# A change to a kernel

A Trainium2 kernel in raw Bass. Each change is traced through the code before it is run; then its result is given, and at the end why.

## The inputs

From the reference program:

~~~python
kernel_name = 'mk_adj_ffn_d1_adj_r2_9f2adb'
~~~

The reference program's inputs, by name, type and shape:

~~~text
x: float32 [2048, 512]
adj: float32 [2048, 2048]
L0_gnn_W_seq: float32 [512, 512]
L0_gnn_a1: float32 [32]
L0_gnn_a2: float32 [32]
L0_gnn_W_out: float32 [512, 512]
L0_gnn_b_out: float32 [512]
L0_ffn_proj: float32 [512, 16]
L0_ffn_C1: float32 [16, 256]
L0_ffn_Win1: float32 [513, 256]
L0_ffn_Wout1: float32 [2048, 256]
L0_ffn_C2: float32 [16, 256]
L0_ffn_Win2: float32 [2049, 256]
L0_ffn_Wout2: float32 [512, 256]
~~~

## The kernel

This version passes the check below. Parts that the changes do not touch are left out, as marked.

~~~python
from contextlib import ExitStack
import concourse.bass as bass
from concourse import mybir
F32 = mybir.dt.float32
F32R = mybir.dt.float32r
BF16 = mybir.dt.bfloat16
F8 = mybir.dt.float8e4
I8 = mybir.dt.int8
I32 = mybir.dt.int32
ALU = mybir.AluOpType
ACT = mybir.ActivationFunctionType
AX = mybir.AxisListType
P = 128
def gat_ffn(nc, x, adj_t, w_seq, a1, a2, w_out, b_out, proj, c1, win1, wout1_t, c2, win2, wout2_t, out):
    N, D = x.shape
    DH = a1.shape[0]
    H = D // DH
    T = N // P
    KD = D // P
    E, R = c1.shape
    KR = R // P
    O = win2.shape[0] - 1
    KO = O // P
    C = 4
    CT = N // C
    EPS = 1e-5
    EDGE = 8.0
    DV = DH + 1
    PART = 3
    SIDE = PART * DV
    GROUP = 4
    NG = T // GROUP
    RING = 2 * GROUP
    SIGNS = 4
    BANKS = 8
    Q_PER_BANK = T // BANKS
    SIGN_ON_DVE = (5, 13)
    POS_ON_POOL = (1, 3, 5, 7, 9, 11, 13, 15)
    act_tiles = [j for j in range(T) if j not in SIGN_ON_DVE]
    pos_dve_tiles = [j for j in range(T) if j not in POS_ON_POOL]
    N_ACT, N_DVE = len(act_tiles), len(SIGN_ON_DVE)
    N_POOL, N_PDVE = len(POS_ON_POOL), len(pos_dve_tiles)
    def up_to(tiles, j):
        return sum(k <= j for k in tiles)
    s1_dram = nc.dram_tensor("s1_rows", [H, N], F32, kind="Internal").ap()
    with ExitStack() as ctx:
        def sem(name):
            return ctx.enter_context(nc.semaphore(name))
        psum = [ctx.enter_context(nc.psum_tensor(f"bank{b}", [P, 512], F32)) for b in range(BANKS)]
        SBUF_FIRST, SBUF_END = 16512, 229344
        size_of = {F32: 4, F32R: 4, BF16: 2, I8: 1, I32: 4}
        at = [SBUF_FIRST]
        def place(name, shape, dt=F32, over=None):
            size = size_of[dt]
            for n in shape[1:]:
                size *= n
            size = -(-size // 32) * 32
            offset = at[0] if over is None else over
            if over is None:
                at[0] += size
            assert offset + size <= SBUF_END, (name, offset + size - SBUF_END)
            return nc.alloc_sbuf_tensor_at(name, shape, dt, offset=offset)
        ident = place("ident", [P, P])
        ROWS_AT = at[0]
# ... lines 65 to 67 left out
        SEQ_AT = at[0]
        seq = place("seq", [P, T, D])
        EDGES_AT = at[0]
# ... lines 71 to 76 left out
        SETUP_AT = at[0]
# ... lines 78 to 104 left out
        HALF = KR * CT
# ... lines 106 to 108 left out
        def z1_parts(c):
            first = 0 if isinstance(c, int) and c == 0 else 9 - 3 * c
            return [z1_eighths[:, bass.ds(first + part, 1), :].rearrange("p a n -> p (a n)") for part in range(2)]
        at[0] = SEQ_AT
        STAGE_AT = at[0]
        PIECE = 2 * D
        stage = [place(f"stage{i}", [P, PIECE]) for i in range(2)]
        W_OUT_AT = at[0]
# ... lines 117 to 139 left out
        c_hl = place("c_hl", [3 * E, 2, R], F32R)
# ... lines 141 to 148 left out
        WORK_AT = at[0]
# ... lines 150 to 156 left out
        ENT_TILES = (range(0, T // C), range(T // C, T))
        ENT_AT_BYTE = (ROWS_AT + 5 * 4 * HALF, WORK_AT + 4 * KR * CT)
# ... lines 159 to 166 left out
        HR = 4
        a_col = place("a_col", [P, T // C, 3 * E], F32, W_OUT_AT + 8 * KD * D + 4 * CT)
# ... lines 169 to 177 left out
        a_t = place("a_t", [3 * E, CT], F32R, W_OUT_AT + 8 * KD * D)
# ... lines 179 to 181 left out
        def flat_kn(a):
            return a.rearrange("p k n -> p (k n)")
        pieces = []
# ... lines 185 to 187 left out
        W_OUT_PIECES = len(pieces)
# ... lines 189 to 194 left out
        WOUT1_PIECES = len(pieces)
# ... lines 196 to 200 left out
        def stage_of(n):
            hi = pieces[n][1]
            return stage[n % 2][0:hi.shape[0], 0:hi.shape[1]]
        ONE = 1
# ... lines 205 to 233 left out
        vals_ready = sem("vals_ready")
        pe_passed_waits = sem("pe_passed_waits")
        sp_passed_waits = sem("sp_passed_waits")
        bank_free = sem("bank_free")
# ... lines 238 to 241 left out
        w_hi_ready = sem("w_hi_ready")
        w_lo_ready = sem("w_lo_ready")
        small_in = sem("small_in")
        small_ready = sem("small_ready")
        hq_in = [sem(f"hq_in{i}") for i in range(2)]
        h_turned = sem("h_turned")
        h_hi_ready = sem("h_hi_ready")
        h_lo_ready = sem("h_lo_ready")
        y_done = sem("y_done")
        y_low_ready = sem("y_low_ready")
        y_exp_ready = sem("y_exp_ready")
# ... lines 253 to 264 left out
        u_ready = sem("u_ready")
        z1_pre_done = sem("z1_pre_done")
        z1_pre_ready = sem("z1_pre_ready")
        k_ready = sem("k_ready")
        ent_step = sem("ent_step")
# ... lines 270 to 273 left out
        a_ready = sem("a_ready")
        a_col_ready = sem("a_col_ready")
        a_turned = sem("a_turned")
        a_t_ready = sem("a_t_ready")
        gate1_done = sem("gate1_done")
        gate2_done = sem("gate2_done")
        gate2_ready = sem("gate2_ready")
        z1_tmp_ready = sem("z1_tmp_ready")
        z1_hi_ready = sem("z1_hi_ready")
        z1_ready = sem("z1_ready")
# ... lines 284 to 288 left out
        z2_tmp_ready = sem("z2_tmp_ready")
# ... lines 290 to 296 left out
        TQ = T // 4
        block = ctx.enter_context(nc.Block())
        @block.sync
        def _(sp):
            for i in range(2):
                sp.sem_inc(out_saved[i], 16)
            for q in range(4):
                sp.dma_start(x_rows[:, q * TQ:(q + 1) * TQ, :], x_view[:, q * TQ:(q + 1) * TQ, :]).then_inc(x_in[q], 16)
# ... lines 305 to 309 left out
            with sp.Fori(1, T // 2) as tp:
                for i in range(2):
                    sp.wait_ge(edges_ready, 2 * tp + i - 1)
                    sp.sem_inc(sp_passed_waits)
                    sp.dma_start(adj_stage[:, i, :], adj_view[bass.ds(2 * tp + i, 1)].rearrange("a p n -> (a p) n"))\
                        .then_inc(adj_in[i], 16)
# ... lines 316 to 320 left out
            def load_s1(h, i):
                sp.dma_start(s1_bc[i][:], s1_dram[bass.ds(h, 1), :].rearrange("a n -> (a n)").partition_broadcast(P))\
                    .then_inc(s1_in[i], 16)
            load_s1(0, 0)
            load_s1(1, 1)
            with sp.Fori(1, H // 2) as hp:
                for i in range(2):
                    sp.wait_ge(neg_cut, SIGNS + T * (2 * hp + i - 1))
                    sp.sem_inc(sp_passed_waits)
                    load_s1(2 * hp + i, i)
            def load_piece(n):
                if n >= 2:
                    sp.wait_ge(w_lo_ready, n - 1)
                src, slot = pieces[n][0], stage_of(n)
                if len(src.shape) == 3:
                    slot = slot.rearrange("p (k n) -> p k n", k=src.shape[1])
                sp.dma_start(slot, src).then_inc(piece_in[n % 2], 16)
            sp.wait_ge(vals_ready, H)
            for n in range(W_OUT_PIECES):
                load_piece(n)
            sp.dma_start(proj_sb[:], proj.rearrange("(k p) n -> p k n", p=P)).then_inc(small_in, 16)
            for k in range(KR):
                sp.dma_start(bias1[:, k:k + 1], win1[D:D + 1, k * P:(k + 1) * P].rearrange("a p -> p a")).then_inc(small_in, 16)
                sp.dma_start(bias2[:, k:k + 1], win2[O:O + 1, k * P:(k + 1) * P].rearrange("a p -> p a")).then_inc(small_in, 16)
            sp.wait_ge(neg_cut, SIGNS + T * H)
            sp.wait_ge(pos_dve, N_PDVE * H)
            sp.wait_ge(pos_pool, N_POOL * H)
            for q in range(2):
                sp.dma_start(x2[:, q * TQ:(q + 1) * TQ, :], x_view[:, q * TQ:(q + 1) * TQ, :]).then_inc(x2_in[q], 16)
            sp.wait_ge(head_done, ONE + H)
            def load_hidden(tp):
                for i in range(2):
                    if tp > 0:
                        sp.wait_ge(h_turned, 2 * tp + i - 1)
                    sp.dma_start(hq[i][:], hidden[:, 2 * tp + i, :]).then_inc(hq_in[i], 16)
            load_hidden(0)
            for s in range(3):
                sp.dma_start(c_raw[s * E:(s + 1) * E, 0, :], c1).then_inc(small_in, 16)
                sp.dma_start(c_raw[s * E:(s + 1) * E, 1, :], c2).then_inc(small_in, 16)
            load_piece(W_OUT_PIECES)
            for tp in range(1, T // 2):
                load_hidden(tp)
                load_piece(W_OUT_PIECES + tp)
                if tp in (1, 2):
                    q = 1 + tp
                    sp.dma_start(x2[:, q * TQ:(q + 1) * TQ, :], x_view[:, q * TQ:(q + 1) * TQ, :]).then_inc(x2_in[q], 16)
            for n in range(W_OUT_PIECES + T // 2, len(pieces)):
                load_piece(n)
            with sp.Fori(0, T // 2) as tp:
                for i in range(2):
                    sp.wait_ge(o_ready, ONE + 2 * tp + i + 1)
                    sp.sem_inc(sp_passed_waits)
                    sp.dma_start(out_view[bass.ds(2 * tp + i, 1)].rearrange("a p n -> (a p) n"), out_rows[:, i, :])\
                        .then_inc(out_saved[i], 16)
            for i in range(2):
                sp.wait_ge(out_saved[i], 16 + 16 * T // 2)
        TPC = T // C
        SMALL_LOADS = 16 * (1 + 2 * KR + 6)
        FINAL_AT = {3: 0, 4: 1, 5: 2, 6: 3}
        GATE2_AT = {7: 0, 8: 1}
        TURN_A_AT = 9
        GATE1_AT = {11: 0, 13: 1}
        ENT_AT = (0, 2, 4, 6)
        ENT_ROOT_AT = (1, 5)
        @block.gpsimd
        def _(pool):
            pool.sem_inc(head_done, ONE)
            nc.gpsimd.memset(ident[:], 1.0).then_inc(ident_ready, 1)
            pool.wait_ge(ident_ready, 1)
            nc.gpsimd.affine_select(out=ident[:], in_=ident[:], compare_op=ALU.is_equal, fill=0.0, base=0,
                                    pattern=[[-1, P]], channel_multiplier=1).then_inc(ident_ready, 1)
            pool.wait_ge(smax_ready, 1)
            nc.gpsimd.partition_all_reduce(guard[:], smax[:], P, bass.bass_isa.ReduceOp.max).then_inc(guard_ready, 1)
            def cut_pos(h, j):
                if j not in POS_ON_POOL:
                    return
                if j % GROUP == min(k for k in POS_ON_POOL if k // GROUP == j // GROUP) % GROUP:
                    pool.wait_ge(bank_passed, BANKS * (NG * h + j // GROUP + 1))
                pool.wait_ge(neg_cut, SIGNS + T * h + j + 1)
                m = masks[j % RING]
                nc.gpsimd.tensor_tensor(m[:, 1, :].bitcast(I32), edges[:, j, :].bitcast(I32), m[:, 0, :].bitcast(I32),
                                        ALU.subtract).then_inc(pos_pool, 1)
            def combine(h):
                pool.wait_ge(scale_ready, h + 1)
                nc.gpsimd.tensor_tensor(scaled[:], sums[:, :, :, 0:DH], scale_n[:].unsqueeze(3).to_broadcast([P, T, 2, DH]),
                                        ALU.mult).then_inc(scaled_ready, 1)
                pool.wait_ge(scaled_ready, h + 1)
                nc.gpsimd.tensor_tensor(hidden[:, :, bass.ds(DH * h, DH)], scaled[:, :, 0, :], scaled[:, :, 1, :],
                                        ALU.add).then_inc(head_done, 1)
            def lo_piece(n):
                pool.wait_ge(w_hi_ready, n + 1)
                nc.gpsimd.tensor_tensor(pieces[n][2], stage_of(n), pieces[n][1].bitcast(F32), ALU.subtract)\
                    .then_inc(w_lo_ready, 1)
            def head(h, is_last):
                for j in range(GROUP, T):
                    cut_pos(h, j)
                if is_last:
                    for n in range(W_OUT_PIECES):
                        lo_piece(n)
                else:
                    for j in range(GROUP):
                        cut_pos(h + 1, j)
                    combine(h)
            pool.wait_ge(edges_ready, T)
            for j in range(GROUP):
                cut_pos(0, j)
            with pool.Fori(0, H - 1) as h:
                head(h, False)
            head(H - 1, True)
            nc.gpsimd.iota(k_int[:], pattern=[[1, E]], base=1, channel_multiplier=0).then_inc(k_ready, 1)
            for n in range(W_OUT_PIECES, len(pieces)):
                lo_piece(n)
            for c in range(C):
                pool.wait_ge(a_ready, min(c, 1) + 1)
                if c > 0:
                    pool.wait_ge(a_turned, c)
                nc.gpsimd.tensor_copy(a_col[:], a_all[:, c * TPC:(c + 1) * TPC, :].bitcast(F32)).then_inc(a_col_ready, 1)
        @block.scalar
        def _(act):
            act.sem_inc(seq_ready, ONE)
            act.sem_inc(gate2_ready, ONE)
            act.sem_inc(h_full_ready, ONE)
            act.wait_ge(dve_step, T + 1 + T)
            nc.scalar.activation(std[:], mean_var[:, :, 1], ACT.Sqrt).then_inc(std_ready, 1)
            def copy_xn_t(t, i):
                act.wait_ge(xn_turned, t + 1)
                act.wait_ge(proj_done, t + 1)
                nc.scalar.activation(xn_t[i][:].rearrange("p k n -> p (k n)"), psum[i][:, :], ACT.Copy).then_inc(xn_t_ready, 1)
            def adj_tile(tp, i):
                act.wait_ge(adj_in[i], 16 * tp + 16)
                nc.scalar.activation(edges[:, bass.ds(2 * tp + i, 1), :].rearrange("p a n -> p (a n)"), adj_stage[:, i, :],
                                     ACT.Copy, scale=EDGE).then_inc(edges_ready, 1)
            def evict_seq(t, i):
                act.wait_ge(proj_done, 2 + t + 1)
                nc.scalar.activation(seq[:, bass.ds(t, 1), :].rearrange("p a d -> p (a d)"), psum[2 + i][:, :], ACT.Copy)\
                    .then_inc(seq_ready, 1)
            copy_xn_t(0, 0)
# ... lines 458 to 472 left out
            def sign(h, i, j):
                if j in SIGN_ON_DVE:
                    return
                act.wait_ge(neg_cut, T * h + j + 1)
                nc.scalar.activation(signs[:, j % SIGNS, :], s1_bc[i][:], ACT.Sign,
                                     bias=s12[:, j, bass.ds(H + h, 1)]).then_inc(signs_act, 1)
            def wait_s1(hp, i):
                act.wait_ge(s1_in[i], 16 * hp + 16)
# ... lines 481 to 493 left out
            wait_s1(H // 2 - 1, 1)
            def hi_piece(n):
                act.wait_ge(piece_in[n % 2], 16 * (n // 2 + 1))
                nc.scalar.activation(pieces[n][1], stage_of(n), ACT.Copy).then_inc(w_hi_ready, 1)
            for j in range(T):
                sign(H - 1, 1, j)
                if j >= T - W_OUT_PIECES:
                    hi_piece(j - (T - W_OUT_PIECES))
            def copy_h_hi(t, i):
                act.wait_ge(h_turned, t + 1)
                act.wait_ge(y_done, t + 1)
                nc.scalar.activation(flat_kn(h_hi[i][:]), psum[i][:, :], ACT.Copy).then_inc(h_hi_ready, 1)
            def exp_y(t, i):
                act.wait_ge(y_done, 2 + t + 1)
                act.wait_ge(x2_ready, t + 1)
                nc.scalar.activation(y_exp[:, i, :], psum[2 + i][:, :], ACT.Relu, scale=-1.0).then_inc(y_low_ready, 1)
                act.wait_ge(y_low_ready, 2 + t + 1)
                nc.scalar.activation(y_exp[:, i, :], y_exp[:, i, :], ACT.Exp, scale=-1.0).then_inc(y_exp_ready, 1)
            def copy_xn2_hi(n, i, column):
                act.wait_ge(xn2_turned, 2 + n + 1)
                nc.scalar.activation(xn2_hi[:, :, bass.ds(column, P)], psum[4 + i][:, :].rearrange("p (k n) -> p k n", k=KD),
                                     ACT.Copy).then_inc(xn2_hi_ready, 1)
            def project_quarter(q):
                with act.Fori(q * TPC // 2, (q + 1) * TPC // 2 - (q == C - 1)) as tp:
                    for i in range(2):
                        t = 2 * tp + i
                        copy_h_hi(t + 1, 1 - i)
                        exp_y(t, i)
                        if q > 0:
                            copy_xn2_hi(t - TPC, i, P * (t - q * TPC))
                if q == C - 1:
                    copy_h_hi(T - 1, 1)
                    for i in range(2):
                        exp_y(T - 2 + i, i)
                        copy_xn2_hi(T - 2 + i - TPC, i, P * (TPC - 2 + i))
            def deviation(q):
                act.wait_ge(var2_ready, q + 1)
                ts = slice(q * TPC, (q + 1) * TPC)
                nc.scalar.activation(std2[:, ts], mean_var2[:, ts, 1], ACT.Sqrt).then_inc(std2_ready, 1)
            def norm_quarter(q):
                for t in range(TPC):
                    copy_xn2_hi(q * TPC + t, t % 2, t * P)
            def z1_pre_quarter(q):
                for k in range(KR):
                    if k == 1:
                        act.wait_ge(u_done, 2 * (q + 1))
                        nc.scalar.activation(u_sb[:, q * TPC:(q + 1) * TPC, :].rearrange("p t e -> p (t e)"),
                                             psum[7][:, 0:TPC * E], ACT.Copy).then_inc(u_ready, 1)
                    act.wait_ge(z1_pre_done, KR * q + k + 1)
                    nc.scalar.activation(z1_pre[:, q, k, :], psum[6][:, :], ACT.Copy).then_inc(z1_pre_ready, 1)
            def ent_root(part, which):
                if which == 0:
                    act.wait_ge(var_ready, part + 1)
                    nc.scalar.activation(col[part]["std"], col[part]["var"], ACT.Sqrt).then_inc(var_std_ready, 1)
                else:
                    act.wait_ge(delta_ready, part + 1)
                    nc.scalar.activation(ent[part]["root"][:], ent[part]["msq"][:], ACT.Sqrt).then_inc(root_ready, 1)
            act.sem_inc(y_low_ready, 2)
            copy_h_hi(0, 0)
            n = W_OUT_PIECES
            for q in range(C):
                if q > 1:
                    z1_pre_quarter(q - 2)
                project_quarter(q)
                deviation(q)
                if q == 2:
                    ent_root(0, 0)
                    ent_root(0, 1)
                for _ in range(2):
                    hi_piece(n)
                    n += 1
            z1_pre_quarter(C - 2)
            norm_quarter(C - 1)
            z1_pre_quarter(C - 1)
            while n < len(pieces):
                hi_piece(n)
                n += 1
            def copy_a_t(c):
                act.wait_ge(a_turned, c + 1)
                nc.scalar.activation(a_t[:], psum[0][0:3 * E, :], ACT.Copy).then_inc(a_t_ready, 1)
            def chunk(c, first, is_last):
                for o in range(KO):
                    n = KO * c + o
                    act.wait_ge(h_done, n + 1)
                    act.wait_ge(h_split, n + 1)
                    nc.scalar.activation(h_full[o % 2][:], psum[1 + o % 3][:, :], ACT.Gelu).then_inc(h_full_ready, 1)
                    if o in GATE2_AT:
                        k = GATE2_AT[o]
                        act.wait_ge(gate2_done, KR * c + k + 1)
                        if k == 0:
                            act.wait_ge(z2_tmp_ready, ONE + KR * c)
                        nc.scalar.activation(gate2[:, k, :], psum[0][:, :], ACT.Copy).then_inc(gate2_ready, 1)
                    if o == TURN_A_AT and not is_last:
                        copy_a_t(c + 1)
                    if first and o in ENT_ROOT_AT:
                        ent_root(1, ENT_ROOT_AT.index(o))
            copy_a_t(0)
            chunk(0, True, False)
            with act.Fori(1, C - 1) as c:
                chunk(c, False, False)
            chunk(C - 1, False, True)
        @block.vector
        def _(dve):
            dve.sem_inc(s12_ready, ONE)
            steps = [0]
            def step(instruction):
                steps[0] += 1
                instruction.then_inc(dve_step, 1)
                dve.wait_ge(dve_step, steps[0])
            for q in range(4):
                dve.wait_ge(x_in[q], 16)
                with dve.Fori(q * TQ, (q + 1) * TQ) as t:
                    nc.vector.bn_stats(stats[:, bass.ds(t, 1), :].rearrange("p a s -> p (a s)"),
                                       x_rows[:, bass.ds(t, 1), :].rearrange("p a s -> p (a s)")).then_inc(dve_step, 1)
            dve.wait_ge(dve_step, T)
# ... lines 609 to 625 left out
            def norm(t, i):
                nc.vector.tensor_scalar(xn[i][:], x_rows[:, bass.ds(t, 1), :].rearrange("p a s -> p (a s)"),
                                        mean_var[:, bass.ds(t, 1), 0:1].rearrange("p a s -> p (a s)"),
                                        rstd[:, bass.ds(t, 1)], ALU.subtract, ALU.mult).then_inc(xn_ready, 1)
            def evict_scores(t, i):
                dve.wait_ge(proj_done, 2 + t + 1)
                nc.vector.tensor_copy(s12[:, bass.ds(t, 1), :].rearrange("p a s -> p (a s)"), psum[4 + i][:, 0:2 * H])\
                    .then_inc(s12_ready, 1)
                nc.vector.tensor_copy(s1_t[:, bass.ds(P * t, P)], psum[6 + i][0:H, 0:P]).then_inc(s12_ready, 1)
# ... lines 635 to 653 left out
            SETUP_STEPS = steps[0]
            SPLIT, SCALE = 5, 3
# ... lines 656 to 673 left out
            def cut(h, i, j):
# ... lines 675 to 677 left out
                if j in SIGN_ON_DVE:
# ... lines 679 to 681 left out
                    dve.wait_ge(signs_dve, N_DVE * h + up_to(SIGN_ON_DVE, j))
                else:
                    dve.wait_ge(signs_act, N_ACT * h + up_to(act_tiles, j))
                nc.vector.tensor_tensor(m[:, 0, :].bitcast(I32), edges[:, j, :].bitcast(I32), g.bitcast(I32),
# ... lines 686 to 708 left out
            def wait_s1(hp, i):
                dve.wait_ge(s1_in[i], 16 * hp + 16)
            dve.sem_inc(neg_cut, SIGNS)
            dve.sem_inc(bank_free, BANKS)
            dve.wait_ge(weights_ready, 4)
            dve.wait_ge(seq_ready, ONE + T)
# ... lines 715 to 719 left out
            def head(h, hp_next, i, is_last):
                for j in range(GROUP, 2 * GROUP):
                    cut(h, i, j)
                if not is_last:
                    split_next(h, i)
                for j in range(2 * GROUP, T):
                    cut(h, i, j)
                if not is_last:
                    wait_s1(hp_next, 1 - i)
                    for j in range(GROUP):
                        cut(h + 1, 1 - i, j)
                empty_banks(h, SETUP_STEPS + SPLIT + (SPLIT + SCALE) * h + (0 if is_last else SPLIT))
            def split_next(h, i):
                dve.wait_ge(bank_passed, BANKS * (NG * h + 2))
                split_values(h + 1, 1 - i, SETUP_STEPS + SPLIT + (SPLIT + SCALE) * h)
# ... lines 735 to 745 left out
            dve.wait_ge(head_done, ONE + H)
            nc.vector.memset(ones[:].bitcast(F32), 1.0).then_inc(small_ready, 1)
            def small_parts():
                dve.wait_ge(small_in, SMALL_LOADS)
                nc.vector.tensor_copy(c_hl[:], c_raw[:]).then_inc(small_ready, 1)
                dve.wait_ge(small_ready, 2)
                nc.vector.tensor_tensor(c_hl[2 * E:3 * E], c_raw[2 * E:3 * E], c_hl[2 * E:3 * E].bitcast(F32), ALU.subtract)\
                    .then_inc(small_ready, 1)
            def cut_h_lo(t, i):
                dve.wait_ge(h_hi_ready, t + 1)
                nc.vector.tensor_tensor(flat_kn(h_lo[i][:]), psum[i][:, :], flat_kn(h_hi[i][:]).bitcast(F32), ALU.subtract)\
                    .then_inc(h_lo_ready, 1)
            def add_x(t, i):
                row = x2[:, bass.ds(t, 1), :].rearrange("p a s -> p (a s)")
                dve.wait_ge(y_low_ready, 2 + t + 1)
                dve.wait_ge(x2_ready, t + 1)
                nc.vector.scalar_tensor_tensor(out=x_plus[:, i, :], in0=psum[2 + i][:, :], scalar=0.0, in1=row,
                                               op0=ALU.max, op1=ALU.add).then_inc(x_plus_ready, 1)
                dve.wait_ge(y_exp_ready, t + 1)
                dve.wait_ge(x_plus_ready, 2 + t + 1)
                nc.vector.scalar_tensor_tensor(out=row, in0=y_exp[:, i, :], scalar=-1.0, in1=x_plus[:, i, :],
                                               op0=ALU.add, op1=ALU.add).then_inc(x2_ready, 1)
                dve.wait_ge(x2_ready, 2 + t + 1)
                nc.vector.bn_stats(stats2[:, bass.ds(t, 1), :].rearrange("p a s -> p (a s)"), row).then_inc(stats2_ready, 1)
            def norm(n, i):
                dve.wait_ge(xn2_turned, n + 1)
                nc.vector.tensor_scalar(xn2[i][:], x2[:, bass.ds(n, 1), :].rearrange("p a s -> p (a s)"),
                                        mean_var2[:, bass.ds(n, 1), 0:1].rearrange("p a s -> p (a s)"),
                                        rstd2[:, bass.ds(n, 1)], ALU.subtract, ALU.mult).then_inc(xn2_ready, 1)
            def cut_xn2_lo(n, i, column):
                dve.wait_ge(xn2_hi_ready, n + 1)
                nc.vector.tensor_tensor(
                    xn2_lo[:, :, bass.ds(column, P)], psum[4 + i][:, :].rearrange("p (k n) -> p k n", k=KD),
                    xn2_hi[:, :, bass.ds(column, P)].bitcast(F32), ALU.subtract)\
                    .then_inc(xn2_lo_ready, 1)
# ... lines 781 to 797 left out
            def moments(q):
                dve.wait_ge(stats2_ready, (q + 1) * TPC)
                for t in range(q * TPC, (q + 1) * TPC):
                    nc.vector.bn_aggr(mean_var2[:, t, :], stats2[:, t, :]).then_inc(mean_var2_ready, 1)
                dve.wait_ge(mean_var2_ready, (q + 1) * TPC)
                ts = slice(q * TPC, (q + 1) * TPC)
                nc.vector.tensor_scalar(mean_var2[:, ts, 1], mean_var2[:, ts, 1], EPS, None, ALU.add).then_inc(var2_ready, 1)
                dve.wait_ge(std2_ready, q + 1)
                nc.vector.reciprocal(rstd2[:, ts], std2[:, ts]).then_inc(rstd2_ready, 1)
                dve.wait_ge(rstd2_ready, q + 1)
            ent_steps = [0]
            def step(instruction):
                ent_steps[0] += 1
                instruction.then_inc(ent_step, 1)
                dve.wait_ge(ent_step, ent_steps[0])
            def over_e(a):
                return a.unsqueeze(2).to_broadcast([P, a.shape[1], E])
            def over_t(a, part):
                return a.unsqueeze(1).to_broadcast([P, len(ENT_TILES[part]), E])
            def views(part):
                e = {n: v[:] for n, v in ent[part].items()}
                return e, {n: v.rearrange("p t e -> p (t e)") for n, v in e.items()}, col[part]
            def ent_constants():
                dve.wait_ge(k_ready, 1)
                step(nc.vector.tensor_copy(k_row[:], k_int[:]))
                step(nc.vector.memset(keep[:], 1.0))
                step(nc.vector.reciprocal(inv_k[:], k_row[:]))
                step(nc.vector.memset(keep[:, :, 0:1], 0.0))
            def ent_norm(part):
                e, _, col = views(part)
                dve.wait_ge(u_ready, (1, C)[part])
                u = u_sb[:, ENT_TILES[part][0]:ENT_TILES[part][-1] + 1, :]
                step(nc.vector.tensor_reduce(col["sum"], u, AX.X, ALU.add))
                step(nc.vector.tensor_scalar(col["mean"], col["sum"], 1.0 / E, None, ALU.mult))
                step(nc.vector.tensor_tensor(e["z"], u, over_e(col["mean"]), ALU.subtract))
                step(nc.vector.tensor_tensor(e["sq"], e["z"], e["z"], ALU.mult))
                step(nc.vector.tensor_reduce(col["sum"], e["sq"], AX.X, ALU.add))
                nc.vector.tensor_scalar(col["var"], col["sum"], 1.0 / E, EPS, ALU.mult, ALU.add).then_inc(var_ready, 1)
            def ent_sort(part):
# ... lines 837 to 842 left out
                step(nc.vector.tensor_tensor(e["z"], e["z"], over_e(col["max"]), ALU.subtract))
                for t in range(len(ENT_TILES[part])):
                    i = nc.vector.max(e["sorted"][:, t, 0:8], e["z"][:, t, :])
                step(i)
                for t in range(len(ENT_TILES[part])):
                    i = nc.vector.match_replace(e["rest"][:, t, :], e["sorted"][:, t, 0:8], e["z"][:, t, :], -1e30)
                step(i)
                for t in range(len(ENT_TILES[part])):
                    i = nc.vector.max(e["sorted"][:, t, 8:16], e["rest"][:, t, :])
                step(i)
            def ent_delta(part):
                e, flat, col = views(part)
                step(nc.vector.tensor_tensor(e["sorted2"], e["sorted"], e["sorted"], ALU.mult))
                kf = keep[:, 0:len(ENT_TILES[part])].rearrange("p t e -> p (t e)")
                step(nc.vector.tensor_tensor_scan(flat["cum"], kf, flat["sorted"], 0.0, ALU.mult, ALU.add))
                step(nc.vector.tensor_tensor_scan(flat["cum2"], kf, flat["sorted2"], 0.0, ALU.mult, ALU.add))
                step(nc.vector.tensor_tensor(e["mean"], e["cum"], over_t(inv_k[:], part), ALU.mult))
                step(nc.vector.tensor_tensor(e["msq"], e["cum2"], over_t(inv_k[:], part), ALU.mult))
                step(nc.vector.tensor_tensor(e["cum"], e["mean"], e["mean"], ALU.mult))
                step(nc.vector.tensor_tensor(e["msq"], e["msq"], e["cum"], ALU.subtract))
                step(nc.vector.tensor_tensor(e["msq"], over_t(inv_k[:], part), e["msq"], ALU.subtract))
                nc.vector.tensor_scalar(e["msq"], e["msq"], 0.0, None, ALU.max).then_inc(delta_ready, 1)
            def ent_values(part):
# ... lines 866 to 879 left out
                nc.vector.tensor_tensor(a[:, :, E:2 * E], e["a"], a[:, :, 0:E].bitcast(F32), ALU.subtract).then_inc(a_ready, 1)
            dve.sem_inc(x_plus_ready, 2)
            dve.sem_inc(x2_ready, 2)
            cut_h_lo(0, 0)
            for q in range(C):
# ... lines 885 to 900 left out
            def start_z1(c, k):
                dve.wait_ge(gate1_done, KR * c + k + 1)
                nc.vector.scalar_tensor_tensor(out=z_tmp[:, k, :], in0=z1_pre[:, bass.ds(c, 1), k, :].rearrange("p a n -> p (a n)"),
                                               scalar=bias1[:, k:k + 1], in1=psum[0][:, :],
                                               op0=ALU.add, op1=ALU.mult).then_inc(z1_tmp_ready, 1)
            def split_z1(c):
                hi, lo = z1_parts(c)
                dve.wait_ge(z1_tmp_ready, KR * (c + 1))
                nc.vector.tensor_copy(hi, z_tmp[:].rearrange("p k n -> p (k n)")).then_inc(z1_hi_ready, 1)
                dve.wait_ge(z1_hi_ready, c + 1)
                nc.vector.tensor_tensor(lo, z_tmp[:].rearrange("p k n -> p (k n)"), hi.bitcast(F32), ALU.subtract).then_inc(z1_ready, 1)
            def start_z2(c):
                dve.wait_ge(gate2_ready, ONE + KR * (c + 1))
                dve.wait_ge(h_used, HR + KO * (c + 1))
                for k in range(KR):
                    nc.vector.scalar_tensor_tensor(out=z_tmp[:, k, :], in0=psum[4 + k][:, :], scalar=bias2[:, k:k + 1],
                                                   in1=gate2[:, k, :], op0=ALU.add, op1=ALU.mult).then_inc(z2_tmp_ready, 1)
            def split_z2(c):
                dve.wait_ge(z2_tmp_ready, ONE + KR * (c + 1))
                dve.wait_ge(o_done, ONE + TPC * c)
                nc.vector.tensor_copy(z2_hi[:], z_tmp[:]).then_inc(z2_hi_ready, 1)
                dve.wait_ge(z2_hi_ready, c + 1)
                nc.vector.tensor_tensor(z2_lo[:], z_tmp[:], z2_hi[:].bitcast(F32), ALU.subtract).then_inc(z2_ready, 1)
            def rows_out(c, t):
                n = TPC * c + t
                dve.wait_ge(o_done, ONE + n + 1)
                dve.wait_ge(out_saved[t % 2], 16 + 16 * ((TPC // 2) * c + t // 2))
                nc.vector.tensor_tensor(out_rows[:, t % 2, :], psum[6 + t % 2][:, :],
                                        x2[:, bass.ds(n, 1), :].rearrange("p a s -> p (a s)"), ALU.add).then_inc(o_ready, 1)
            def split_h(c, o):
                n = KO * c + o
                dve.wait_ge(h_full_ready, ONE + n + 1)
                dve.wait_ge(h_used, n + 1)
                nc.vector.tensor_copy(hr_hi[o % HR][:], h_full[o % 2][:]).then_inc(h_hi_cut, 1)
                dve.wait_ge(h_hi_cut, n + 1)
                nc.vector.tensor_tensor(hr_lo[o % HR][:], h_full[o % 2][:], hr_hi[o % HR][:].bitcast(F32), ALU.subtract)\
                    .then_inc(h_split, 1)
            def chunk(c, first, is_last):
                if not first:
                    dve.wait_ge(z1_ready, c + 1)
                    start_z2(c - 1)
                for o in range(KO):
                    split_h(c, o)
                    if o == 0 and not first:
                        split_z2(c - 1)
                    if o in FINAL_AT and not first:
                        rows_out(c - 1, FINAL_AT[o])
                    if first and o in ENT_AT:
                        (ent_norm, ent_sort, ent_delta, ent_values)[ENT_AT.index(o)](1)
                    if o in GATE1_AT and not is_last:
                        k = GATE1_AT[o]
                        if k == 0:
                            dve.wait_ge(z1_ready, c + 1)
                            if not first:
                                dve.wait_ge(z2_ready, c)
                        start_z1(c + 1, k)
                        if k == KR - 1:
                            split_z1(c + 1)
            dve.sem_inc(h_split, 2)
            dve.sem_inc(z2_tmp_ready, ONE)
            dve.sem_inc(o_ready, ONE)
            dve.wait_ge(z1_pre_ready, KR * C)
            for k in range(KR):
                start_z1(0, k)
            split_z1(0)
            chunk(0, True, False)
            with dve.Fori(1, C - 1) as c:
                chunk(c, False, False)
            chunk(C - 1, False, True)
            start_z2(C - 1)
            split_z2(C - 1)
            for t in range(TPC):
                rows_out(C - 1, t)
        @block.tensor
        def _(pe):
            mm = nc.tensor.matmul
            def turn_xn(t, i):
                pe.wait_ge(xn_ready, t + 1)
                for k in range(KD):
                    m = nc.tensor.transpose(psum[i][:, k * P:(k + 1) * P], xn[i][:, k * P:(k + 1) * P], ident[:])
                m.then_inc(xn_turned, 1)
            def project(t, i):
                pe.wait_ge(xn_t_ready, t + 1)
                for k in range(KD):
                    mm(psum[2 + i][:, :], xn_t[i][:, k, :], w_seq_sb[:, k, :], start=(k == 0), stop=(k == KD - 1))
                for k in range(KD):
                    mm(psum[4 + i][:, 0:2 * H], xn_t[i][:, k, :], wa[:, k, :], start=(k == 0), stop=(k == KD - 1))
                for k in range(KD):
                    m = mm(psum[6 + i][0:H, 0:P], wa[:, k, 0:H], xn_t[i][:, k, :], start=(k == 0), stop=(k == KD - 1))
                m.then_inc(proj_done, 1)
            pe.sem_inc(proj_done, 2)
            pe.wait_ge(ident_ready, 2)
            pe.wait_ge(w_seq_in, 16)
# ... lines 994 to 1007 left out
            def group(h, i, g):
# ... lines 1009 to 1016 left out
                for b in range(BANKS):
                    if g == 0:
                        pe.wait_ge(bank_free, BANKS * h + b + 1)
                    if g == 0 or b == 0:
                        pe.sem_inc(pe_passed_waits)
                    for j in js:
                        for q in range(Q_PER_BANK):
                            for s in range(2):
                                at = (q * 2 + s) * SIDE
                                n = b * Q_PER_BANK + q
                                m = mm(psum[b][:, at:at + SIDE], masks[j % RING][:, s, n * P:(n + 1) * P].bitcast(F8),
                                       vals[i][:, j, s].rearrange("p a d -> p (a d)"),
                                       start=(j == 0 and q == 0 and s == 0), stop=(j == T - 1), skip_group_check=True)
                    m.then_inc(bank_passed, 1)
            pe.sem_inc(bank_passed, 2 * BANKS)
            pe.wait_ge(seq_ready, ONE + T)
            with pe.Fori(0, H // 2) as hp:
# ... lines 1034 to 1036 left out
            HI_LO = ((0, 0), (1, 0), (0, 1))
            def turn_h(t, i, saved):
                pe.wait_ge(hq_in[i], saved)
                pe.wait_ge(h_lo_ready, t + 1)
                for k in range(KD):
                    m = nc.tensor.transpose(psum[i][:, k * P:(k + 1) * P], hq[i][:, k * P:(k + 1) * P], ident[:])
                m.then_inc(h_turned, 1)
            def out_project(t, i):
                pe.wait_ge(h_lo_ready, 2 + t + 1)
                pe.wait_ge(x_plus_ready, t + 1)
                left, right = (h_hi[i], h_lo[i]), (w_out_hi, w_out_lo)
                for k in range(KD):
                    for l, r in HI_LO:
                        mm(psum[2 + i][:, :], left[l][:, k, :], right[r][:, k, :], start=(k == 0 and l == r), stop=False)
                mm(psum[2 + i][:, :], ones[:], b_hi[:], start=False, stop=False)
                mm(psum[2 + i][:, :], ones[:], b_lo[:], start=False, stop=True).then_inc(y_done, 1)
            def turn_xn2(n, i):
                pe.wait_ge(xn2_ready, n + 1)
                pe.wait_ge(xn2_lo_ready, n + 1)
                for k in range(KD):
                    m = nc.tensor.transpose(psum[4 + i][:, k * P:(k + 1) * P], xn2[i][:, k * P:(k + 1) * P], ident[:])
                m.then_inc(xn2_turned, 1)
            def project_quarter(q):
# ... lines 1060 to 1071 left out
            def z1_pre_part(q, r):
                left, right = (win1_hi, win1_lo), (xn2_hi, xn2_lo)
                if KR * q + r > 0:
                    pe.wait_ge(z1_pre_ready, KR * q + r)
                for k in range(KD):
                    for l, s in HI_LO:
                        rhs = (xn2_hi, xn2_lo)[s][:, k, :]
                        m = mm(psum[6][:, :], left[l][:, k, r * P:(r + 1) * P], rhs, start=(k == 0 and l == s),
                               stop=(k == KD - 1 and s == 1))
                m.then_inc(z1_pre_done, 1)
            def scores(q, tiles):
                for t in tiles:
                    pe.wait_ge(xn2_lo_ready, 2 + q * TPC + t + 1)
                    column = slice(t * P, (t + 1) * P)
                    for k in range(KD):
                        mm(psum[7][:, t * E:(t + 1) * E], xn2_hi[:, k, column].bitcast(F32), proj_sb[:, k, :],
                           start=(k == 0), stop=False)
                        m = mm(psum[7][:, t * E:(t + 1) * E], xn2_lo[:, k, column].bitcast(F32), proj_sb[:, k, :],
                               start=False, stop=(k == KD - 1))
                m.then_inc(u_done, 1)
            def first_factor(q):
                pe.wait_ge(w_lo_ready, WIN1_PIECES)
                if q == 0:
                    pe.wait_ge(small_in, SMALL_LOADS)
                else:
                    pe.wait_ge(u_ready, q)
                scores(q, range(TPC - 1))
                pe.wait_ge(xn2_lo_ready, 2 + (q + 1) * TPC)
                z1_pre_part(q, 0)
                scores(q, [TPC - 1])
                z1_pre_part(q, 1)
            pe.sem_inc(h_lo_ready, 2)
            pe.sem_inc(y_done, 2)
            pe.sem_inc(xn2_turned, 2)
            pe.sem_inc(xn2_lo_ready, 2)
            pe.wait_ge(bank_free, BANKS * (H + 1))
            turn_h(0, 0, 16)
            pe.wait_ge(w_lo_ready, W_OUT_PIECES)
            pe.wait_ge(small_ready, 1)
            for q in range(C):
                project_quarter(q)
                if q > 0:
                    first_factor(q - 1)
            for t in range(TPC):
                turn_xn2((C - 1) * TPC + t, t % 2)
            first_factor(C - 1)
            pe.wait_ge(small_ready, 3)
            def turn_a(c):
                pe.wait_ge(a_col_ready, c + 1)
                pe.sem_inc(pe_passed_waits)
                for t in range(TPC):
                    m = nc.tensor.transpose(psum[0][0:3 * E, t * P:(t + 1) * P], a_col[:, t, :], ident[:])
                m.then_inc(a_turned, 1)
            def gate(which, r, done):
                mm(psum[0][:, :], c_hl[:, which, r * P:(r + 1) * P], a_t[:], start=True, stop=True).then_inc(done, 1)
            def gate1(c, r):
                if r == 0:
                    pe.wait_ge(a_t_ready, c + 1)
                else:
                    pe.wait_ge(z1_tmp_ready, KR * c + r)
                gate(0, r, gate1_done)
            def final(c, t):
                pe.wait_ge(z2_ready, c + 1)
                pe.wait_ge(o_ready, ONE + TPC * c + max(t - 1, 0))
                left, right = (z2_hi, z2_lo), (wout2_hi, wout2_lo)
                for k in range(KR):
                    for l, s in HI_LO:
                        m = mm(psum[6 + t % 2][:, :], left[l][:, k, t * P:(t + 1) * P], right[s][:, k, :],
                               start=(k == 0 and l == s), stop=(k == KR - 1 and s == 1))
                m.then_inc(o_done, 1)
            def chunk(c, first, is_last):
                z1 = [part.rearrange("p (k n) -> p k n", k=KR) for part in z1_parts(c)]
                def up(o):
                    if o == 0:
                        pe.wait_ge(z1_ready, c + 1)
                    pe.wait_ge(h_full_ready, ONE + KO * c + max(o - 2, 0))
                    if first and o % (PIECE // P) == 0:
                        pe.wait_ge(w_lo_ready, WIN1_PIECES + KR * (o // (PIECE // P) + 1))
                    pe.sem_inc(pe_passed_waits)
                    left = (wout1_hi, wout1_lo)
                    for k in range(KR):
                        for l, s in HI_LO:
                            m = mm(psum[1 + o % 3][:, :], left[l][:, k, o * P:(o + 1) * P], z1[s][:, k, :],
                                   start=(k == 0 and l == s), stop=(k == KR - 1 and s == 1))
                    m.then_inc(h_done, 1)
                def down(o):
                    pe.wait_ge(h_split, 2 + KO * c + o + 1)
                    if o == 0:
                        pe.wait_ge(z2_tmp_ready, ONE + KR * c)
                    if first and o % (PIECE // R) == 0:
                        pe.wait_ge(w_lo_ready, WOUT1_PIECES + o // (PIECE // R) + 1)
                    left, right = (win2_hi, win2_lo), (hr_hi[o % HR], hr_lo[o % HR])
                    for r in range(KR):
                        for l, s in HI_LO:
                            m = mm(psum[4 + r][:, :], left[l][:, o, r * P:(r + 1) * P], right[s][:],
                                   start=(o == 0 and l == s), stop=(o == KO - 1 and s == 1))
                    m.then_inc(h_used, 1)
                up(0)
                up(1)
                for o in range(2, KO):
                    up(o)
                    down(o - 2)
                    if o in FINAL_AT and not first:
                        final(c - 1, FINAL_AT[o])
                    if o in GATE2_AT:
                        k = GATE2_AT[o]
                        if k == 0:
                            pe.wait_ge(z1_tmp_ready, KR * (c + 1))
                        else:
                            pe.wait_ge(gate2_ready, ONE + KR * c + k)
                        gate(1, k, gate2_done)
                    if o == TURN_A_AT and not is_last:
                        pe.wait_ge(gate2_ready, ONE + KR * (c + 1))
                        turn_a(c + 1)
                    if o in GATE1_AT and not is_last:
                        gate1(c + 1, GATE1_AT[o])
                down(KO - 2)
                down(KO - 1)
            pe.sem_inc(h_used, HR)
            pe.sem_inc(o_done, ONE)
            turn_a(0)
            for r in range(KR):
                gate1(0, r)
            chunk(0, True, False)
            pe.wait_ge(w_lo_ready, len(pieces))
            with pe.Fori(1, C - 1) as c:
                chunk(c, False, False)
            chunk(C - 1, False, True)
            for t in range(TPC):
                final(C - 1, t)
_INS = ['x', 'adj', 'L0_gnn_W_seq', 'L0_gnn_a1', 'L0_gnn_a2', 'L0_gnn_W_out', 'L0_gnn_b_out', 'L0_ffn_proj', 'L0_ffn_C1',
        'L0_ffn_Win1', 'L0_ffn_Wout1', 'L0_ffn_C2', 'L0_ffn_Win2', 'L0_ffn_Wout2']
_TRANSPOSED = ('adj', 'L0_ffn_Wout1', 'L0_ffn_Wout2')
def kernel(**inputs):
    import numpy as _np
    import concourse.bacc as _bacc
    from concourse import mybir as _mybir
    from concourse.bass_utils import run_bass_kernel_spmd as _run
    nc = _bacc.Bacc("TRN2", target_bir_lowering=False, num_devices=1)
    arrays, args = {}, []
    for name in _INS:
        a = _np.asarray(inputs[name])
        a = _np.ascontiguousarray(a.T if name in _TRANSPOSED else a)
        arrays[f"in_{name}_dram"] = a
        args.append(nc.dram_tensor(f"in_{name}_dram", a.shape, _mybir.dt.from_np(a.dtype), kind="ExternalInput").ap())
    n, d = inputs['x'].shape
    args.append(nc.dram_tensor("out_0_dram", (n, d), _mybir.dt.float32, kind="ExternalOutput").ap())
# ... lines 1219 to 1222 left out
~~~

## The check

Each version is built for the chip and then run in the instruction-level simulator with its race detector on. The run must end, and the outputs must be finite and agree with the reference within bounds. A version can fail by a data race, a semaphore race, a deadlock, NaN or inf, wrong values, a read of memory that it has not written, or a refusal by the build. The simulator fills memory that was never written with NaN and refuses most reads of bytes that still belong to an earlier tile. The race detector takes semaphore waits and drains, with what follows from them, as order. Queue order serves between TensorE's matmuls and transposes, except in the row-tile case below; on another engine it does not order a compute instruction's write after an earlier compute instruction's read, whatever the distance. It also counts as data races, when nothing orders them, two engines on one PSUM bank and 32-partition quadrant, reads included; two matmuls from different row tiles of one tiling mode into one bank and quadrant; and two Pool instructions in which different Q7 cores both read or both write the same 16 partitions, the cores being counted from each operand's start partition. A wait on an engine's compute instruction covers its earlier compute instructions. Most reads of SBUF or PSUM bytes last written under another tensor's name are refused, padding included.

## Change 1, to the kernel above

~~~diff
--- before.py
+++ after.py
@@ -358,13 +358,18 @@
                 sp.dma_start(c_raw[s * E:(s + 1) * E, 0, :], c1).then_inc(small_in, 16)
                 sp.dma_start(c_raw[s * E:(s + 1) * E, 1, :], c2).then_inc(small_in, 16)
             load_piece(W_OUT_PIECES)
+            load_piece(W_OUT_PIECES + 1)
+            n = W_OUT_PIECES + 2
             for tp in range(1, T // 2):
                 load_hidden(tp)
-                load_piece(W_OUT_PIECES + tp)
-                if tp in (1, 2):
-                    q = 1 + tp
+                if tp % 2:
+                    for _ in range(2 if tp > 1 else 0):
+                        load_piece(n)
+                        n += 1
+                elif tp // 2 + 1 < 4:
+                    q = tp // 2 + 1
                     sp.dma_start(x2[:, q * TQ:(q + 1) * TQ, :], x_view[:, q * TQ:(q + 1) * TQ, :]).then_inc(x2_in[q], 16)
-            for n in range(W_OUT_PIECES + T // 2, len(pieces)):
+            for n in range(n, len(pieces)):
                 load_piece(n)
             with sp.Fori(0, T // 2) as tp:
                 for i in range(2):
@@ -428,13 +433,19 @@
                 head(h, False)
             head(H - 1, True)
             nc.gpsimd.iota(k_int[:], pattern=[[1, E]], base=1, channel_multiplier=0).then_inc(k_ready, 1)
-            for n in range(W_OUT_PIECES, len(pieces)):
-                lo_piece(n)
-            for c in range(C):
+            def copy_a(c):
                 pool.wait_ge(a_ready, min(c, 1) + 1)
                 if c > 0:
                     pool.wait_ge(a_turned, c)
                 nc.gpsimd.tensor_copy(a_col[:], a_all[:, c * TPC:(c + 1) * TPC, :].bitcast(F32)).then_inc(a_col_ready, 1)
+            for n in range(W_OUT_PIECES, WOUT1_PIECES + 3):
+                lo_piece(n)
+            pool.wait_ge(y_done, 2 + T)
+            copy_a(0)
+            for n in range(WOUT1_PIECES + 3, len(pieces)):
+                lo_piece(n)
+            for c in range(1, C):
+                copy_a(c)
         @block.scalar
         def _(act):
             act.sem_inc(seq_ready, ONE)
@@ -533,6 +544,8 @@
             def norm_quarter(q):
                 for t in range(TPC):
                     copy_xn2_hi(q * TPC + t, t % 2, t * P)
+                    if t == 1:
+                        copy_a_t(0)
             def z1_pre_quarter(q):
                 for k in range(KR):
                     if k == 1:
@@ -548,6 +561,9 @@
                 else:
                     act.wait_ge(delta_ready, part + 1)
                     nc.scalar.activation(ent[part]["root"][:], ent[part]["msq"][:], ACT.Sqrt).then_inc(root_ready, 1)
+            def copy_a_t(c):
+                act.wait_ge(a_turned, c + 1)
+                nc.scalar.activation(a_t[:], psum[0][0:3 * E, :], ACT.Copy).then_inc(a_t_ready, 1)
             act.sem_inc(y_low_ready, 2)
             copy_h_hi(0, 0)
             n = W_OUT_PIECES
@@ -563,14 +579,13 @@
                     hi_piece(n)
                     n += 1
             z1_pre_quarter(C - 2)
+            hi_piece(n)
+            n += 1
             norm_quarter(C - 1)
             z1_pre_quarter(C - 1)
             while n < len(pieces):
                 hi_piece(n)
                 n += 1
-            def copy_a_t(c):
-                act.wait_ge(a_turned, c + 1)
-                nc.scalar.activation(a_t[:], psum[0][0:3 * E, :], ACT.Copy).then_inc(a_t_ready, 1)
             def chunk(c, first, is_last):
                 for o in range(KO):
                     n = KO * c + o
@@ -582,12 +597,13 @@
                         act.wait_ge(gate2_done, KR * c + k + 1)
                         if k == 0:
                             act.wait_ge(z2_tmp_ready, ONE + KR * c)
+                            if first:
+                                act.wait_ge(w_lo_ready, len(pieces))
                         nc.scalar.activation(gate2[:, k, :], psum[0][:, :], ACT.Copy).then_inc(gate2_ready, 1)
                     if o == TURN_A_AT and not is_last:
                         copy_a_t(c + 1)
                     if first and o in ENT_ROOT_AT:
                         ent_root(1, ENT_ROOT_AT.index(o))
-            copy_a_t(0)
             chunk(0, True, False)
             with act.Fori(1, C - 1) as c:
                 chunk(c, False, False)
@@ -959,11 +975,12 @@
             dve.sem_inc(h_split, 2)
             dve.sem_inc(z2_tmp_ready, ONE)
             dve.sem_inc(o_ready, ONE)
-            dve.wait_ge(z1_pre_ready, KR * C)
             for k in range(KR):
                 start_z1(0, k)
+            dve.wait_ge(z1_pre_done, KR * C)
             split_z1(0)
             chunk(0, True, False)
+            dve.wait_ge(w_lo_ready, len(pieces))
             with dve.Fori(1, C - 1) as c:
                 chunk(c, False, False)
             chunk(C - 1, False, True)
@@ -1089,6 +1106,20 @@
                         m = mm(psum[7][:, t * E:(t + 1) * E], xn2_lo[:, k, column].bitcast(F32), proj_sb[:, k, :],
                                start=False, stop=(k == KD - 1))
                 m.then_inc(u_done, 1)
+            def turn_a(c):
+                pe.wait_ge(a_col_ready, c + 1)
+                pe.sem_inc(pe_passed_waits)
+                for t in range(TPC):
+                    m = nc.tensor.transpose(psum[0][0:3 * E, t * P:(t + 1) * P], a_col[:, t, :], ident[:])
+                m.then_inc(a_turned, 1)
+            def gate(which, r, done):
+                mm(psum[0][:, :], c_hl[:, which, r * P:(r + 1) * P], a_t[:], start=True, stop=True).then_inc(done, 1)
+            def gate1(c, r):
+                if r == 0:
+                    pe.wait_ge(a_t_ready, c + 1)
+                else:
+                    pe.wait_ge(z1_tmp_ready, KR * c + r)
+                gate(0, r, gate1_done)
             def first_factor(q):
                 pe.wait_ge(w_lo_ready, WIN1_PIECES)
                 if q == 0:
@@ -1096,8 +1127,12 @@
                 else:
                     pe.wait_ge(u_ready, q)
                 scores(q, range(TPC - 1))
+                if q == C - 1:
+                    gate1(0, 0)
                 pe.wait_ge(xn2_lo_ready, 2 + (q + 1) * TPC)
                 z1_pre_part(q, 0)
+                if q == C - 1:
+                    gate1(0, 1)
                 scores(q, [TPC - 1])
                 z1_pre_part(q, 1)
             pe.sem_inc(h_lo_ready, 2)
@@ -1114,22 +1149,10 @@
                     first_factor(q - 1)
             for t in range(TPC):
                 turn_xn2((C - 1) * TPC + t, t % 2)
+                if t == 1:
+                    turn_a(0)
+            pe.wait_ge(small_ready, 3)
             first_factor(C - 1)
-            pe.wait_ge(small_ready, 3)
-            def turn_a(c):
-                pe.wait_ge(a_col_ready, c + 1)
-                pe.sem_inc(pe_passed_waits)
-                for t in range(TPC):
-                    m = nc.tensor.transpose(psum[0][0:3 * E, t * P:(t + 1) * P], a_col[:, t, :], ident[:])
-                m.then_inc(a_turned, 1)
-            def gate(which, r, done):
-                mm(psum[0][:, :], c_hl[:, which, r * P:(r + 1) * P], a_t[:], start=True, stop=True).then_inc(done, 1)
-            def gate1(c, r):
-                if r == 0:
-                    pe.wait_ge(a_t_ready, c + 1)
-                else:
-                    pe.wait_ge(z1_tmp_ready, KR * c + r)
-                gate(0, r, gate1_done)
             def final(c, t):
                 pe.wait_ge(z2_ready, c + 1)
                 pe.wait_ge(o_ready, ONE + TPC * c + max(t - 1, 0))
@@ -1189,9 +1212,6 @@
                 down(KO - 1)
             pe.sem_inc(h_used, HR)
             pe.sem_inc(o_done, ONE)
-            turn_a(0)
-            for r in range(KR):
-                gate1(0, r)
             chunk(0, True, False)
             pe.wait_ge(w_lo_ready, len(pieces))
             with pe.Fori(1, C - 1) as c:
~~~

### Trace

1. Hunks in order.
   - SP: the weight-piece loads move to a pair before the `tp` loop and pairs at odd `tp`. The `x2` quarters 2 and 3 move to `tp` 2 and 4. Touched: `stage`, `piece_in`, `x2_in`.
   - Pool: `copy_a(0)` runs after piece `WOUT1_PIECES + 2` and after `pool.wait_ge(y_done, 2 + T)`. The other lo pieces follow it.
   - ACT: `copy_a_t(0)` enters `norm_quarter` after `t == 1`, one `hi_piece` runs before `norm_quarter(C - 1)`, and a `w_lo_ready` wait precedes the first `gate2` write.
   - DVE: the `z1_pre_ready` wait goes, `z1_pre_done` is awaited before `split_z1(0)`, and a `w_lo_ready` wait precedes the Fori.
   - PE: `turn_a(0)` follows the second `turn_xn2` of quarter 3. `gate1(0, 0)` and `gate1(0, 1)` go inside `first_factor(3)`, and the `small_ready` wait moves ahead of it. All three use bank 0.

2. Constants. `KD * P` fills a 512-column bank, so D = 512 and KD = 4. The tile lists and O index give T = 16, TPC = 4, CT = 512, KR = 2, KO = 16, with pieces 1024 columns wide. Let W = `W_OUT_PIECES`. The waits in `up` and `down` then fit win1 as 1 piece, wout1 as 4, win2 as 4 and wout2 as 1. So `WOUT1_PIECES` = W+5, `len(pieces)` = W+10, and Pool's first range is W..W+7. The lines that build `pieces` are left out; the counts are inferred.

3. Does the SP order cycle? W and W+1 load first. At `tp` = 3 it loads W+2 and W+3, at 5 W+4 and W+5, at 7 W+6 and W+7, then W+8 and W+9.
   - `load_piece(W+3)` waits for `w_lo_ready` W+2, the lo of W+1, whose hi follows ACT's `project_quarter(0)`. That quarter copies h tiles 1 to 4, and tile 4 was loaded at `tp` = 2.
   - At `tp` = 5, W+5 needs lo of W+3, after ACT quarter 1, which needs h tile 8, loaded at `tp` = 4.
   - At `tp` = 7, W+7 needs lo of W+5, after ACT quarter 2, which needs tile 12, loaded at `tp` = 6.
   No cycle in the printed lines.

4. Are the `x2` quarters late enough to starve anything? Quarter 2 (tiles 8 to 11) is issued at `tp` = 2 after `h_turned` 4, quarter 3 at `tp` = 4 after `h_turned` 8. Tile 8 first matters in quarter 2 and tile 12 in quarter 3. The `x2_in` waits are left out; later issue cannot create an overwrite that the earlier issue avoided.

5. ACT's extra piece W+8: its load waits for `w_lo_ready` W+7, which is lo of W+6. Pool reaches that before `copy_a(0)`, and hi of W+6 precedes on ACT. W+8 shares `stage[n % 2]` with W+6, whose lo is the awaited one. The destination, by count the last win2 piece, is written earlier than before; its placement is left out, though three win2 pieces were already written in the loop.

6. Does the new meeting of PE, Pool and ACT deadlock? PE finishes `turn_xn2` of tiles 12 and 13, then `turn_a(0)` waits `a_col_ready` 1. Pool needs hi W..W+7, all issued by ACT before `norm_quarter(3)`. It needs `y_done` 18: PE contributes 2 and sixteen `out_project`, all before these turns. It needs `a_ready` 1 from `ent_values(0)`. ACT's part-0 roots come at `q == 2`, so `ent_values(0)` can run thereafter, but its call site lies in the left-out DVE quarter loop. Only a call after the norm of quarter 3's later tiles could block. ACT waits `a_turned` 1 after copying tile 13, in the same order as PE. The printed part closes.

7. Bytes of `a_t` and `a_col`. They sit at `W_OUT_AT + 8 * KD * D` and 2048 bytes beyond, right behind the two `w_out` halves of 8192 bytes each. Could PE still be reading the bias or `ones` there? `y_done` 18 is posted by the last `out_project`, so the reads are over before Pool writes. ACT's `a_t` follows through `a_turned`.

8. Bank 0. The last h turn in it is tile 14, read by `copy_h_hi` and `cut_h_lo`. `out_project` waits `h_lo_ready`, and the lo cut itself waits for the hi copy, so both reads end before `turn_a(0)`. `gate1(0, 0)` waits `a_t_ready` 1, past ACT's read. `gate1(0, 1)` waits `z1_tmp_ready` 1, past DVE's read. Each gate is one `start=True` matmul, so the bank-wide clear that the Trainium skill's PSUM page describes harms no open group; `scores` and `z1_pre_part` are in banks 7 and 6.

9. Does removing `dve.wait_ge(z1_pre_ready, KR * C)` expose a read? `start_z1(0, k)` reads `z1_pre[:, 0]`. PE's `z1_pre_part(2, 1)` waited `z1_pre_ready` 5 before `gate1(0, 0)`, so `gate1_done` carries increments 1 and 2. Later chunks read `z1_pre` after `split_h` waits `h_full_ready`; ACT's Gelu follows all eight copies, and a wait on an engine's compute instruction covers its earlier compute instructions. `bias1` was awaited by DVE in `small_parts`.

10. `z_tmp` is now written while PE still multiplies quarter 3. `ENT_AT_BYTE` puts ent part 1 at `WORK_AT + 4 * KR * CT`, which suggests `z_tmp` holds the first 4096 bytes of the work area. If hq, `h_hi` or `xn2` lie there, every PE read of them precedes `gate1(0, 0)`, since all turns come before `first_factor(3)`. `xn2_hi` and `xn2_lo` there would race; their placement is left out. `z1_parts(0)` uses eighths 0 and 1, and `split_z1(0)` still waits `z1_pre_done` 8, after the last `scores` and `z1_pre_part`, as an overlay of xn2 there would require.

11. Does `gate1(0, 1)` stall? PE has passed `xn2_lo_ready` 18 and `z1_pre_part(3, 0)`. DVE, done with tile 15, runs `start_z1(0, 0)` on `gate1_done` 1. Then `gate1(0, 1)`, `scores`, `z1_pre_part(3, 1)`, whose wait on `z1_pre_ready` 7 ACT meets. ACT's `u_done` 8 comes from `scores(3, [3])`, awaited only at `k == 1`, after copying part 0. No cycle. `small_ready` 3 needs loads `first_factor(0)` already awaited; the call of `small_parts` is left out.

12. The lost order that `copy_a_t(0)` used to carry: all lo pieces done. Gate2 is guarded at c = 0 by `act.wait_ge(w_lo_ready, len(pieces))`; `z2_hi`, `z2_lo` and `out_rows` are first written inside DVE's Fori or later, behind its wait. Written in chunk 0 without it are, among others, `h_full`, `hr_hi` and `hr_lo`; the hr ring is 16384 bytes, the size of both `w_out` halves. Gate2 plus `out_rows` is 8192 bytes, the size of the two stages, so the guards match the likely overlays. W+9's hi precedes ACT's wait, so neither new wait locks.

13. `copy_a(1)` waits `a_ready` 2 and `a_turned` 1, so `a_col` is not overwritten early; `turn_a(1)` at o = 9 comes after part 1 of ent, at o = 6. Banks 1 to 5 in `chunk(0)` stay covered by `z1_ready`, `xn2_lo_ready` and `h_full_ready`.

14. Weighing. No certain fault is found. The riskiest new access is DVE's early `z_tmp` write, closed for work-area readers by `gate1_done`; next is PE's wait for `a_col`, resting on an unseen call of `ent_values(0)`. The forecast is a pass, with unseen placements as the doubt.

Verdict before the run: it passes the check (chance of passing: 75 in 100).

### Result

The version passed the check.

## Why change 1 passed

A near version failed with a data race:

~~~text
RaceCondition: Single-core race (core 0)
WRITE(gate2_169) without proper synchronization with prior op READ(stage0_98) which is Pool instruction #183, but this WRITE is only synchronized with Pool instructions through #181.
Prior Instruction I-510 :  PL TensorTensor wait:S[w_hi_ready]>=13 out=[dt.float32r@wout2_lo_106_set:[[1024, 128], [1, 1024]]] in=[dt.float32@stage0_98_set:[[1024, 128], [1, 1024]], dt.float32@wout2_hi_105_set:[[1024, 128], [1, 1024]]] op=AluOpType.subtract  update:S[w_lo_ready]++1
[cut]
~~~

From that version to this one:

~~~diff
--- before.py
+++ after.py
@@ -598,4 +598,6 @@
                         if k == 0:
                             act.wait_ge(z2_tmp_ready, ONE + KR * c)
+                            if first:
+                                act.wait_ge(w_lo_ready, len(pieces))
                         nc.scalar.activation(gate2[:, k, :], psum[0][:, :], ACT.Copy).then_inc(gate2_ready, 1)
                     if o == TURN_A_AT and not is_last:
@@ -979,4 +981,5 @@
             split_z1(0)
             chunk(0, True, False)
+            dve.wait_ge(w_lo_ready, len(pieces))
             with dve.Fori(1, C - 1) as c:
                 chunk(c, False, False)
~~~

It could most easily have broken at ACT's first `gate2` write, which shares bytes with the weight staging. In the old kernel `copy_a_t(0)` stood before `chunk(0, True, False)`. Through `a_turned` and `a_col_ready` it waited for Pool's `copy_a(0)`, which followed every `lo_piece`. With `copy_a(0)` moved ahead of the last pieces, that order is gone.

In the near version `WRITE(gate2_169)` meets Pool #183, the subtract that reads `stage0_98` and writes `wout2_lo` under `w_hi_ready>=13`, so it is piece 12. The ordering reaches only #181. By the printed order that is likely `copy_a(0)`, which stands between pieces 10 and 11 and which ACT has awaited through `copy_a_t(0)`. The other waits reach no further. ACT's own `hi_piece(12)` waits for a load, and `load_piece(12)` waits for `w_lo_ready` 11, which is the lo of piece 10. On PE, `down(4)` waits for only `WOUT1_PIECES + 2` = 10.

The added `act.wait_ge(w_lo_ready, len(pieces))` waits for 13, past #183. It cannot lock, because ACT issues every `hi_piece` before `chunk(0, True, False)`.

The deciding rule comes from the message and the check: a write after another engine's read needs semaphore order.

On a chip. No chip run of this version is shown, and a pass in the simulator leaves that open.

The trace in hindsight. The forecast was right. Step 12 decided it: it names the order lost with `copy_a_t(0)` and the guard that replaces it.



The message settles two inferences. Piece 12 is the `wout2` piece, so with step 2's count of ten pieces after W, W = 3 and `len(pieces)` = W+10 = 13. `gate2` does overlap `stage0`, which step 12 called likely.

The pass settles, for the checker, the doubts in steps 5, 6, 7 and 10: the win2 destination, the `ent_values(0)` call, the `a_t` bytes and the `z_tmp` placement. Those steps rested on left-out lines, as did step 4 for the `x2_in` waits and steps 9 and 11 for the `small_parts` call.

To carry over. When a copy or wait that stood behind a whole queue of work is moved earlier, list the later writes that relied on it for buffer reuse, and check that each has its own wait for the last reader of the shared bytes.
